# A change to a kernel

A Trainium2 kernel in raw Bass. Each change is traced through the code before it is run; then its result is given, and at the end why.

## The inputs

The reference program's inputs, by name, type and shape:

~~~text
x: float32 [128, 128, 128]
adj: int32 [128, 128, 128]
nodemask: float32 [128, 128]
L0_gnn_W: float32 [128, 128]
L0_gnn_a: float32 [32]
L1_gnn_W: float32 [128, 128]
L1_gnn_a: float32 [256, 1]
L2_gnn_W_fwd: float32 [128, 128]
L2_gnn_W_bwd: float32 [128, 128]
L2_gnn_W_loop: float32 [128, 128]
L2_gnn_Wg_fwd: float32 [128, 128]
L2_gnn_Wg_bwd: float32 [128, 128]
L2_gnn_Wg_loop: float32 [128, 128]
L2_gnn_b_fwd: float32 [39, 128]
L2_gnn_b_bwd: float32 [39, 128]
L2_gnn_b_loop: float32 [1, 128]
L2_gnn_bg_fwd: float32 [39, 128]
L2_gnn_bg_bwd: float32 [39, 128]
L2_gnn_bg_loop: float32 [1, 128]
L3_gnn_Wq: float32 [4, 128, 32]
L3_gnn_Wk: float32 [4, 128, 32]
L3_gnn_Wv: float32 [4, 128, 32]
L3_gnn_Wo: float32 [128, 128]
L3_gnn_bo: float32 [128]
~~~

## The kernel

This version passes the check below. Parts that the changes do not touch are left out, as marked.

~~~python
import math
import concourse.bass as bass
from concourse import mybir
from contextlib import ExitStack
F32 = mybir.dt.float32
BF16 = mybir.dt.bfloat16
I32 = mybir.dt.int32
ALU = mybir.AluOpType
ACT = mybir.ActivationFunctionType
AX_X = mybir.AxisListType.X
B = 128
N = 128
D = 128
EPS = 1e-5
NG = 4
T = B // NG
RING = 4
BANK = 512
LOOP0, LOOP1 = 2, 30
def need(eng, sem, value):
    if isinstance(value, int) and value <= 0:
        return
    eng.wait_ge(sem, value)
# ... lines 24 to 32 left out
def known(t):
    return isinstance(t, int)
def constants(nc, tsb, sem, sb, pb, c, k):
    k["ident"] = sb("ident", [N, N], F32)
# ... lines 37 to 58 left out
    if True:
# ... lines 60 to 72 left out
        loaded, cast, zeroed, made, mult = (sem(f"const_{n}") for n in ("loaded", "cast", "zeroed", "made", "mult"))
        summed, root = sem("const_summed"), sem("const_root")
        rowed = sem("const_rowed")
        loads = [(k["ident"], c["ident"]), (k["w0"], c["w0"]), (w0t, c["w0t"]), (w1, c["w1"]), (k["w1t"], c["w1t"]),
# ... lines 77 to 79 left out
        rows = 0
        with nc.Block() as block:
# ... lines 82 to 94 left out
            def _(dve):
# ... lines 96 to 103 left out
                for n, p in zip(("pick1", "pick2"), picks):
                    nc.vector.tensor_copy(k[n][:, :, :], p[:, :].rearrange("p (r o) -> p r o", o=1).to_broadcast([N, 4, N]))
                dve.wait_ge(loaded, 16 * len(loads))
                nc.vector.tensor_copy(k["identb"][:, :], k["ident"][:, :])
# ... lines 108 to 131 left out
                nc.vector.tensor_copy(k["wa1rep"][:, :], pb[0][:, 16:17].to_broadcast([D, N]))
# ... lines 133 to 139 left out
            @block.scalar
            def _(act):
                act.wait_ge(summed, 1)
                nc.scalar.activation(k["ebound"][:, :], pb[1][:, 0:2], ACT.Sqrt, scale=1.01 * D).then_inc(root, 1)
            @block.tensor
            def _(pe):
                pe.wait_ge(loaded, 16 * len(loads))
                pe.wait_ge(made, 1)
                nc.tensor.matmul(pb[0][:, 0:16], w0t[:, :], a0blk[:, :, :].rearrange("p e h -> p (e h)"), start=True, stop=True)
                nc.tensor.matmul(pb[0][:, 16:18], w1[:, :], a1c[:, :], start=True, stop=True)
# ... lines 150 to 161 stand in the diff
    xt = sb("xt0", [D, RING, NG, N], F32)
    adj = sb("adj0", [N, RING, NG, N], BF16)
    es = sb("es0", [N, RING, 66], F32)
    one = sb("one0", [N, 1], F32)
    parts = sb("parts0", [N, 2, 8, 32], BF16)
    rest = sb("rest0", [N, 8, 8], F32)
    top = sb("top0", [N, 2], F32)
    top1 = sb("top10", [1, 2], F32)
    rows = sb("rows0", [N, RING, 3 * N + 8], BF16)
# ... lines 171 to 181 stand in the diff
    with nc.Block() as block:
        @block.sync
        def _(sp):
            def load_xt(n, slot):
                need(sp, s["w"], n - 3)
                sp.dma_start(xt[:, slot, :, :], xt_dgn[:, bass.ds(n * NG, NG), :]).then_inc(xt_in[slot], 16)
            def load_x(n, slot):
                need(sp, s["y_out"], n - 3)
                sp.dma_start(xr[:, slot, :, :], x_ngd[:, bass.ds(n * NG, NG), :]).then_inc(x_in[slot], 16)
            for n in range(RING):
# ... lines 192 to 203 left out
        def _(pool):
            def load_adj(n, slot):
                need(pool, s["p"], NG * (n - 3))
                pool.dma_start(adj[:, slot, :, :], adjt[:, bass.ds(n * NG, NG), :]).then_inc(adj_in[slot], 16)
            def split(n, slot):
                e = es[:, slot, 0:64].rearrange("p (a r) -> p a r", r=8)
                c = parts[:, slot % 2]
                need(pool, s["es"], n + 1)
                need(pool, s["rt"], n - 1)
                nc.gpsimd.tensor_tensor(c[:, :, 0:8], e, one[:, :].rearrange("p (a r) -> p a r", a=1).to_broadcast([N, 8, 8]), ALU.mult).then_inc(s["hi"], 1)
                need(pool, s["hi"], n + 1)
                nc.gpsimd.tensor_tensor(rest[:, :, :], e, c[:, :, 0:8], ALU.subtract).then_inc(s["rest"], 1)
            def split_low(n, slot):
                c = parts[:, slot % 2]
                need(pool, s["rest"], n + 1)
                nc.gpsimd.tensor_tensor(c[:, :, 8:16], rest[:, :, :], one[:, :].rearrange("p (a r) -> p a r", a=1).to_broadcast([N, 8, 8]), ALU.mult).then_inc(s["mid"], 1)
# ... lines 220 to 226 stand in the diff
            for n in range(2):
                load_adj(n, n)
            nc.gpsimd.memset(one[:, :], 1.0)
            nc.gpsimd.memset(parts[:, :, :, 24:32], 0.0).then_inc(s["set"], 1)
            for n in range(3):
                split(n, n)
                split_low(n, n)
            def step(t, slot, lap):
                a2, a3, c0 = (slot + 2) % RING, (slot + 3) % RING, (slot - 1) % RING
                in2 = not known(t) or t + 2 < T
                in3 = not known(t) or t + 3 < T
                if in3:
                    split(t + 3, a3)
                if not known(t) or t >= 1:
                    residual(t - 1, c0, lap - (1 if slot == 0 else 0))
# ... lines 242 to 248 left out
        def _(act):
            def copy_e(n, slot):
                need(act, s["e"], n + 1)
                nc.scalar.copy(es[:, slot, :], E[:, 0:66]).then_inc(s["es"], 1)
            def bases(n, slot):
                need(act, s["es"], n + 3)
                need(act, s["q"], NG * (n - 1))
                sh = es[:, (slot + 2) % RING, 64:66]
                nc.scalar.activation(yv[:, slot % 2, :, hd].rearrange("p (a h) -> p a h", h=4),
                                     es[:, slot, 0:64].rearrange("p (a k h) -> p a k h", k=2, h=4)[:, :, 1, :], ACT.Exp,
                                     bias=sh[:, 1:2], scale=0.2).then_inc(s["b"], 1)
                nc.scalar.activation(floor[:, slot % 2:slot % 2 + 1], sh[:, 0:1], ACT.Exp).then_inc(s["floor"], 1)
            def evac_rows(n, slot):
                need(act, s["rt"], n + 1)
                nc.scalar.copy(rows[:, slot, 0:3 * N], E[:, 128:128 + 3 * N]).then_inc(s["rows"], 1)
# ... lines 264 to 269 stand in the diff
            copy_e(2, 2)
            bases(0, 0)
            exps(0, 0, 0)
            evac_rows(1, 1)
# ... lines 274 to 279 stand in the diff
                exps(t, 2, slot)
# ... lines 281 to 289 stand in the diff
                need(dve, s["es"], n + 1)
                nc.vector.reduce_max(top[:, slot % 2:slot % 2 + 1], es[:, slot, 0:64], AX_X).then_inc(s["top"], 1)
            def top_all(n, slot):
                need(dve, s["rows"], n + 1)
                nc.vector.reduce_max(top1[0:1, slot % 2:slot % 2 + 1], rows[0:1, slot, 2 * N:3 * N + 1], AX_X).then_inc(s["top1"], 1)
            def values(n, slot):
                need(dve, s["w"], n + 1)
                need(dve, s["b"], n + 1)
                y = yv[:, slot % 2]
                nc.vector.tensor_tensor(y[:, :, 0:hd], W[:, :].rearrange("p (r d) -> p r d", d=hd), y[:, :, hd:w].to_broadcast([N, NG * H, hd]),
                                        ALU.mult).then_inc(s["y"], 1)
            def weights(n, g, slot, lap):
                if g == 0:
                    need(dve, adj_in[slot], 16 * (lap + 1))
                    need(dve, s["floor"], n + 1)
                need(dve, s["ex"], NG * n + g + 1)
                need(dve, s["q"], NG * n + g - 1)
# ... lines 307 to 322 stand in the diff
                for g in range(NG):
                    at = n * NG + g
                    nc.vector.bn_stats(stats[:, bass.ds(at, 1), :].rearrange("p o d -> p (o d)"),
                                       yres[:, bass.ds(at, 1), :].rearrange("p o d -> p (o d)"))
# ... lines 327 to 334 stand in the diff
                    top_all(n, n)
            values(0, 0)
            def step(t, slot, lap):
# ... lines 338 to 344 stand in the diff
                weights(t, 2, slot, lap)
                if not known(t) or t + 2 < T:
# ... lines 347 to 357 stand in the diff
        def _(pe):
            def e_columns(n, slot, lap):
                need(pe, s["es"], n)
                need(pe, s["rows"], n - 1)
                if not known(n) or n < T:
                    need(pe, xt_in[slot], 16 * (lap + 1))
                    for g in range(NG):
                        ins = nc.tensor.matmul(e_ps[:, g * 16:(g + 1) * 16], xt[:, slot, g, :], k["wa0p"][:, :], start=True, stop=True,
                                               skip_group_check=True)
                if not known(n) or n >= 2:
                    need(pe, s["top1"], n - 1)
                    for a, weight in enumerate((weight_16, weight_02)):
                        ins = nc.tensor.matmul(b_col[:, a:a + 1], weight[:, :], top1[0:1, slot % 2:slot % 2 + 1], start=True, stop=True,
                                               skip_group_check=True)
                ins.then_inc(s["e"], 1)
            def e_rows(n, slot):
                need(pe, s["lo"], n + 1)
                need(pe, s["top"], n + 1)
                need(pe, s["es"], n + 2)
                for a in range(2):
                    nc.tensor.matmul(r_ps[:, a * N:(a + 1) * N], parts[:, slot % 2, 4 * a:4 * a + 4, :].rearrange("p a r -> p (a r)"),
                                     k["identb"][:, :], start=True, stop=True, skip_group_check=True)
                nc.tensor.matmul(b_row, top[:, slot % 2:slot % 2 + 1], k["ident"][:, :], start=True, stop=True,
                                 skip_group_check=True).then_inc(s["rt"], 1)
            def hidden(n, slot):
                need(pe, s["y"], n)
                for g in range(NG):
                    ins = nc.tensor.matmul(W[:, g * D:(g + 1) * D], xt[:, slot, g, :], k["w0"][:, :], start=True, stop=True)
                ins.then_inc(s["w"], 1)
            def scores(n, g, slot):
                kk = NG * n + g
                if g == 0:
                    need(pe, s["rows"], n + 1)
                need(pe, s["p"], kk - 1)
                at = [slice(32 * (2 * (g % 2) + half), 32 * (2 * (g % 2) + half) + 32) for half in range(2)]
                for half in range(2):
                    nc.tensor.matmul(S[g % 2][:, half * BANK:(half + 1) * BANK], rows[at[half], slot, g // 2 * N:(g // 2 + 1) * N],
                                     k["pick2"][at[half], :, :].rearrange("p h n -> p (h n)"), start=True, stop=False, skip_group_check=True)
                for h in range(4):
                    for half in range(2):
                        c = half * BANK + h * N
                        ins = nc.tensor.matmul(S[g % 2][:, c:c + N], k["pick1"][at[half], h, :], rows[at[half], slot, g // 2 * N:(g // 2 + 1) * N],
                                               start=False, stop=(h == 3), skip_group_check=True)
                ins.then_inc(s["s"], 1)
# ... lines 402 to 414 stand in the diff
            e_rows(0, 0)
            e_columns(2, 2, 0)
            hidden(0, 0)
            scores(0, 0, 0)
            scores(0, 1, 0)
            e_rows(1, 1)
            def step(t, slot, lap):
                a1, a2, a3, c0 = (slot + 1) % RING, (slot + 2) % RING, (slot + 3) % RING, (slot - 1) % RING
                in1 = not known(t) or t + 1 < T
                if not known(t) or t >= 1:
                    attend(t - 1, 3, c0)
                scores(t, 2, slot)
# ... lines 427 to 432 stand in the diff
                    e_rows(t + 2, a2)
# ... lines 434 to 444 stand in the diff
    v = sb(f"sv{L}", [N, B], F32)
    me, ve, mo, vo = (stats[:, :, n] for n in (1, 2, 4, 5))
    with nc.Block() as block:
        @block.vector
        def _(dve):
            nc.vector.tensor_tensor(mean[:, :], me, mo, ALU.add).then_inc(s["link"], 1)
            nc.vector.tensor_tensor(d[:, :], me, mo, ALU.subtract).then_inc(s["link"], 1)
            nc.vector.tensor_tensor(v[:, :], ve, vo, ALU.add).then_inc(s["link"], 1)
            dve.wait_ge(s["link"], 3)
# ... lines 454 to 459 left out
            nc.vector.reciprocal(rstd[:, :], v[:, :]).then_inc(s["link"], 1)
# ... lines 461 to 467 left out
def normalized(nc, dve, s, xr, yres, mean, rstd, n, slot):
    for g in range(NG):
        at = n * NG + g
        ins = nc.vector.tensor_scalar(xr[:, slot, g, :], yres[:, bass.ds(at, 1), :].rearrange("p o d -> p (o d)"),
                                      mean[:, bass.ds(at, 1)], rstd[:, bass.ds(at, 1)], ALU.subtract, ALU.mult)
    ins.then_inc(s["ln"], 1)
def single(nc, sb, sem, pb, k, yres, stats, mean, rstd, nmr, dmin, adjt):
    w, R8 = D + 1, 8
    XT, AB = pb[0], [pb[1], pb[6]]
    WE, Q = (pb.pair(b).rearrange("p (g f) -> p g f", g=NG)[:, :, 0:w] for b in (2, 4))
    xt = sb("xt1", [D, 2, NG * N], F32)
# ... lines 479 to 481 left out
    yv = sb("yv1", [N, 2, NG, w], F32)
    pp = sb("pp1", [N, 2, NG * N], F32)
    rec = sb("rec1", [N, 2, NG], F32)
    oo = sb("oo1", [N, 2, NG * D], F32)
    ee = sb("ee1", [N, 2, NG * D], F32)
    s = {n: sem(f"l1_{n}") for n in "ln xt_tr xt ab a we bc y p q rec dmin o e z y_out".split()}
    adj_in = [sem(f"l1_adj_in{r}") for r in range(R8)]
    end = 26
    def flat(at):
        return yres[:, bass.ds(at, 1), :].rearrange("p o d -> p (o d)")
    with nc.Block() as block:
        @block.gpsimd
        def _(pool):
            def load_adj(n, slot):
                need(pool, s["p"], n - 3)
                pool.dma_start(adj[:, slot, :, :], adjt[:, bass.ds(n * NG, NG), :]).then_inc(adj_in[slot], 16)
            def residual(n, slot):
                need(pool, s["z"], n + 1)
                nc.gpsimd.tensor_tensor(yres[:, bass.ds(n * NG, NG), :], oo[:, slot % 2].rearrange("p (g d) -> p g d", g=NG), xr[:, slot],
                                        ALU.add).then_inc(s["y_out"], 1)
            for n in range(3):
                load_adj(n, n)
            def step(t, slot, lap):
# ... lines 505 to 511 left out
        def _(act):
            def normalize(n, slot):
                need(act, s["y_out"], n - 5)
                for g in range(NG):
                    at = n * NG + g
                    ins = nc.scalar.activation(xr[:, slot, g, :], flat(at), ACT.Identity, bias=nmr[:, bass.ds(at, 1)], scale=rstd[:, bass.ds(at, 1)])
                ins.then_inc(s["ln"], 1)
            def evac_xt(n, slot):
                need(act, s["xt_tr"], n + 1)
                need(act, s["we"], n - 1)
                nc.scalar.copy(xt[:, slot % 2, :], XT[:, :]).then_inc(s["xt"], 1)
# ... lines 523 to 525 left out
            def column_exp(n, slot):
# ... lines 527 to 530 left out
                nc.scalar.activation(yv[:, slot % 2, :, D], e2, ACT.Exp, bias=k["mneg"][:, :]).then_inc(s["bc"], 1)
            def elu(n, slot):
                need(act, s["o"], n + 1)
                nc.scalar.activation(ee[:, slot % 2, :], oo[:, slot % 2, :], ACT.Exp, bias=k["minusone"][:, :]).then_inc(s["e"], 1)
# ... lines 535 to 545 left out
            def step(t, slot, lap):
# ... lines 547 to 559 left out
        def _(dve):
            def values(n, slot):
                need(dve, s["bc"], n + 1)
                y = yv[:, slot % 2]
                nc.vector.scalar_tensor_tensor(y[:, :, 0:D], WE[:, :, 0:D], 1.0, y[:, :, D:w].to_broadcast([N, NG, D]),
                                               ALU.add, ALU.mult).then_inc(s["y"], 1)
            def weights(n, slot, lap):
                need(dve, s["a"], n + 1)
                need(dve, adj_in[slot], 16 * (lap + 1))
                need(dve, s["q"], n - 1)
                for g in range(NG):
                    ins = nc.vector.scalar_tensor_tensor(pp[:, slot % 2, g * N:(g + 1) * N], AB[slot % 2][:, g * N:(g + 1) * N],
                                                         cc[:, slot % 2, g:g + 1], adj[:, slot, g, :], ALU.max, ALU.mult)
                ins.then_inc(s["p"], 1)
            def denominators(n, slot):
                need(dve, s["q"], n + 1)
                den = Q[:, :, D]
                nc.vector.reciprocal(rec[:, slot % 2], den).then_inc(s["rec"], 1)
                need(dve, s["dmin"], n)
                nc.vector.tensor_tensor(dmin[:, 0:NG], dmin[:, 0:NG], den, ALU.min).then_inc(s["dmin"], 1)
            def divide(n, slot):
                need(dve, s["rec"], n + 1)
                need(dve, s["y_out"], n - 1)
                nc.vector.tensor_tensor(oo[:, slot % 2, :].rearrange("p (g d) -> p g d", d=D), Q[:, :, 0:D],
                                        rec[:, slot % 2].rearrange("p (g o) -> p g o", o=1).to_broadcast([N, NG, D]),
                                        ALU.mult).then_inc(s["o"], 1)
            def elu(n, slot):
                need(dve, s["e"], n + 1)
                o = oo[:, slot % 2, :]
                nc.vector.scalar_tensor_tensor(o, ee[:, slot % 2, :], 1.0, o, ALU.min, ALU.max).then_inc(s["z"], 1)
            def statistics(n, slot):
                need(dve, s["y_out"], n + 1)
                for g in range(NG):
                    at = n * NG + g
                    nc.vector.bn_stats(stats[:, bass.ds(at, 1), :].rearrange("p o d -> p (o d)"), flat(at))
            values(0, 0)
            weights(0, 0, 0)
            def step(t, slot, lap):
                if not known(t) or t + 1 < T:
                    values(t + 1, (slot + 1) % R8)
                    weights(t + 1, (slot + 1) % R8, lap + (slot + 1) // R8)
# ... lines 601 to 605 left out
                divide(t, slot)
# ... lines 607 to 611 left out
        def _(pe):
            def transpose_x(n, slot):
                need(pe, s["ln"], n + 1)
                need(pe, s["xt"], n)
                for g in range(NG):
                    ins = nc.tensor.transpose(XT[:, g * N:(g + 1) * N], xr[:, slot, g, :], k["ident"][:, :])
                ins.then_inc(s["xt_tr"], 1)
            def expand(n, slot):
# ... lines 620 to 624 left out
                for g in range(NG):
                    ins = nc.tensor.matmul(WE[:, g, :], xt[:, slot % 2, g * N:(g + 1) * N], k["w1e"][:, :], start=True, stop=True,
                                           skip_group_check=True)
                ins.then_inc(s["we"], 1)
            def attend(n, slot):
# ... lines 630 to 632 left out
                for g in range(NG):
                    ins = nc.tensor.matmul(Q[:, g, :], pp[:, slot % 2, g * N:(g + 1) * N], yv[:, slot % 2, g, :],
# ... lines 635 to 648 left out
def relational(nc, sb, sem, pb, k, yres, stats, mean, rstd, adjbad, adj_mgn):
    PT, HG, O = pb[0], [pb.pair(1), pb.pair(3)], [pb[5], pb[6]]
    xr = sb("x2", [N, RING, NG, D], F32)
    xt = sb("xt2", [D, 2, NG, N], F32)
# ... lines 653 to 656 left out
    vp = [sb(f"v{p}2", [N, 2, NG, D], BF16) for p in ("hi", "mid", "lo")]
    sq = sb("sq2", [N, NG * N], BF16)
    s = {n: sem(f"l2_{n}") for n in "ln xt_tr xt hg tanh v vhi vrest vmid vlo o y_out y1 check".split()}
    adj_in = [sem(f"l2_adj_in{r}") for r in range(RING)]
    y1 = sb("y12", [N, NG, D], F32)
    with nc.Block() as block:
        @block.gpsimd
        def _(pool):
            def load_adj(n, slot):
                need(pool, s["o"], n - 3)
                need(pool, s["check"], n - 3)
                pool.dma_start(adj[:, slot, :, :], adj_mgn[:, bass.ds(n * NG, NG), :]).then_inc(adj_in[slot], 16)
            def rest(n, slot):
# ... lines 670 to 673 left out
            def low(n, slot):
# ... lines 675 to 689 left out
        def _(act):
            def evac_xt(n, slot):
                need(act, s["xt_tr"], n + 1)
                need(act, s["hg"], n - 1)
                nc.scalar.copy(xt[:, slot % 2].rearrange("p g n -> p (g n)"), PT[:, :]).then_inc(s["xt"], 1)
# ... lines 695 to 699 left out
            def high(n, slot):
                need(act, s["v"], n + 1)
                need(act, s["o"], n - 1)
                nc.scalar.copy(vp[0][:, slot % 2], vv[:, slot % 2]).then_inc(s["vhi"], 1)
            def mid(n, slot):
                need(act, s["vrest"], n + 1)
                nc.scalar.copy(vp[1][:, slot % 2], vrest[:, slot % 2]).then_inc(s["vmid"], 1)
            def check(n, slot, lap):
                need(act, adj_in[slot], 16 * (lap + 1))
                need(act, s["check"], n)
                nc.scalar.activation(sq[:, :], adj[:, slot].rearrange("p g n -> p (g n)"), ACT.Square, bias=k["minushalf"][:, :],
                                     accum_out=adjbad[:, bass.ds(n, 1)]).then_inc(s["check"], 1)
# ... lines 712 to 729 left out
        def _(dve):
# ... lines 731 to 739 left out
            def finish(n, slot):
                need(dve, s["o"], n + 1)
                nc.vector.scalar_tensor_tensor(yres[:, bass.ds(n * NG, NG), :], O[slot % 2].rearrange("p (g d) -> p g d", g=NG), 0.0,
                                               xr[:, slot, :, :], ALU.max, ALU.add).then_inc(s["y_out"], 1)
# ... lines 744 to 770 left out
                    ins = nc.tensor.transpose(PT[:, g * N:(g + 1) * N], xr[:, slot, g, :], k["ident"][:, :])
# ... lines 772 to 799 left out
def heads(nc, sb, sem, pb, k, yres, stats, mean, rstd, rsum, adjt):
    H, E = 4, 32
    SCALE = E ** -0.5
    LN40 = 40.0 * math.log(2.0)
    S = [pb[h] for h in range(H)]
    XV, QO, KD, WF = pb[4], pb[5], pb[6], pb[7]
    xr = sb("x3", [N, RING, NG, D], F32)
    xt = sb("xt3", [D, 2, NG * N], F32)
# ... lines 808 to 817 left out
    pp = sb("pp3", [N, 2, H, NG * N], F32)
# ... lines 819 to 824 left out
    rec = sb("rec3", [D, 2, NG * N], F32)
    on = sb("on3", [D, 2, NG * N], F32)
    s = {n: sem(f"l3_{n}") for n in ("set ln xt_tr xt q qt kk kt v va q2 k2 f fm frow f1 fall nb nota s p o den log rec on "
                                     "w y_out").split()}
    adj_in = [sem(f"l3_adj_in{r}") for r in range(RING)]
    with nc.Block() as block:
        @block.gpsimd
        def _(pool):
            def load_adj(n, slot):
                need(pool, s["nota"], n - 3)
                pool.dma_start(adj[:, slot, :].rearrange("p (g n) -> p g n", g=NG),
                               adjt[:, bass.ds(n * NG, NG), :]).then_inc(adj_in[slot], 16)
# ... lines 837 to 851 left out
        def _(act):
            def evac_xt(n, slot):
                need(act, s["xt_tr"], n + 1)
                need(act, s["v"], n - 1)
                nc.scalar.copy(xt[:, slot % 2, :], XV[:, :]).then_inc(s["xt"], 1)
            def evac_q(n, slot):
# ... lines 858 to 860 left out
                nc.scalar.copy(qt[:, slot % 2, :], QO[:, :]).then_inc(s["qt"], 1)
# ... lines 862 to 868 left out
            def reciprocals(n, slot):
# ... lines 870 to 874 left out
                nc.scalar.activation(rec[:, slot % 2, :], lden[:, :], ACT.Exp, scale=-1.0, bias=shift[:, :],
                                     accum_out=rsum[:, bass.ds(n, 1)]).then_inc(s["rec"], 1)
# ... lines 877 to 880 left out
            act.wait_ge(s["set"], 1)
# ... lines 882 to 893 left out
        def _(dve):
# ... lines 895 to 911 left out
            def bound(n, slot):
                need(dve, s["f"], n + 1)
                need(dve, s["frow"], n - 1)
                nc.vector.reduce_max(fm[:, slot % 2:slot % 2 + 1], WF[:, :], AX_X).then_inc(s["fm"], 1)
            def bound_max(n, slot):
                need(dve, s["frow"], n + 1)
                need(dve, s["fall"], n - 1)
                nc.vector.reduce_max(f1[0:1, slot % 2:slot % 2 + 1], frow, AX_X).then_inc(s["f1"], 1)
# ... lines 920 to 923 left out
            def divide(n, slot):
                need(dve, s["o"], n + 1)
                need(dve, s["rec"], n + 1)
                need(dve, s["w"], n - 1)
                nc.vector.tensor_tensor(on[:, slot % 2, :], QO[:, :], rec[:, slot % 2, :], ALU.mult).then_inc(s["on"], 1)
            def finish(n, slot):
                need(dve, s["w"], n + 1)
                nc.vector.tensor_tensor(yres[:, bass.ds(n * NG, NG), :], WF[:, :].rearrange("p (g d) -> p g d", g=NG),
                                        xr[:, slot, :, :], ALU.add).then_inc(s["y_out"], 1)
# ... lines 933 to 940 left out
            nc.vector.tensor_scalar(far[:, :], k["ident"][:, :], -2.0 ** 100, None, ALU.mult)
            nc.vector.memset(shift[:, :], LN40)
            nc.vector.memset(onesh[:, :], 1.0).then_inc(s["set"], 1)
# ... lines 944 to 947 left out
            def step(t, slot, lap):
                a1, a3, c0 = (slot + 1) % RING, (slot + 3) % RING, (slot - 1) % RING
# ... lines 950 to 973 left out
        def _(pe):
# ... lines 975 to 979 left out
                    ins = nc.tensor.transpose(XV[:, g * N:(g + 1) * N], xr[:, slot, g, :], k["ident"][:, :])
# ... lines 981 to 1000 left out
            def bound_row(n, slot):
                need(pe, s["fm"], n + 1)
                nc.tensor.matmul(frow, fm[:, slot % 2:slot % 2 + 1], k["ident"][:, :], start=True, stop=True).then_inc(s["frow"], 1)
# ... lines 1004 to 1006 left out
            def scores(n, slot):
# ... lines 1008 to 1013 left out
                for g in range(NG):
                    c = slice(g * N, (g + 1) * N)
                    for h in range(H):
                        r = slice(h * E, (h + 1) * E)
                        ins = nc.tensor.matmul(S[h][:, c], kt[r, slot % 2, c], qt[r, slot % 2, c], start=False, stop=(g == NG - 1),
                                               skip_group_check=True)
# ... lines 1020 to 1029 left out
            def denominators(n, slot):
                need(pe, s["kt"], min(n + 2, T) if known(n) else n + 2)
                for h in range(H):
                    ins = nc.tensor.matmul(KD[h * E:(h + 1) * E, :], onesh[:, :], pp[:, slot % 2, h, :], start=True, stop=True,
                                           skip_group_check=True)
                ins.then_inc(s["den"], 1)
# ... lines 1036 to 1051 left out
            pe.wait_ge(s["set"], 1)
            def step(t, slot, lap):
                a1, a2, c0 = (slot + 1) % RING, (slot + 2) % RING, (slot - 1) % RING
# ... lines 1055 to 1074 left out
def write_out(nc, sb, sem, yres, mean, rstd, out_ngd):
    xo = sb("xo", [N, RING, NG, D], F32)
    s = {n: sem(f"out_{n}") for n in ("ln",)}
    out_done = [sem(f"out_done{r}") for r in range(RING)]
    with nc.Block() as block:
# ... lines 1080 to 1088 left out
        def _(sp):
            with sp.Fori(0, T // RING) as i:
                for r in range(RING):
                    sp.wait_ge(s["ln"], i * RING + r + 1)
                    sp.dma_start(out_ngd[:, bass.ds((i * RING + r) * NG, NG), :], xo[:, r, :, :]).then_inc(out_done[r], 16)
            for r in range(RING):
                sp.wait_ge(out_done[r], 16 * (T // RING))
class General:
    def __init__(self, nc, sb, pb, k, c, out_ngd):
        self.nc, self.pb, self.k, self.c, self.out = nc, pb, k, c, out_ngd
# ... lines 1099 to 1103 left out
        self.xt = sb("g_xt", [D, N], F32)
# ... lines 1105 to 1123 left out
    def sems(self, sem, stage):
        self.own, self.operands, self.product, self.arguments, self.activated, self.loaded, self.stored = (
            sem(f"{stage}_{n}") for n in "own operands product arguments activated loaded stored".split())
        self.counts = dict.fromkeys(("own", "product", "activated"), 0)
    def link(self, ins):
        self.counts["own"] += 1
        ins.then_inc(self.own, 1)
        self.nc.vector.wait_ge(self.own, self.counts["own"])
# ... lines 1132 to 1139 left out
    def prepare(self, nc, tsb, sem):
        k, c = self.k, self.c
        self.sems(sem, "prepare")
# ... lines 1143 to 1170 left out
    def dve_softmax(self, dve, scores, slope, scale):
# ... lines 1172 to 1177 left out
        self.link(nc.vector.reduce_max(sm[:, 0:1], e[:, :], AX_X))
        self.by_act(nc.vector.tensor_scalar(e[:, :], e[:, :], sm[:, 0:1], None, ALU.subtract))
        self.link(nc.vector.tensor_tensor(e2[:, :], e2[:, :], self.mask[:, :], ALU.mult))
        self.link(nc.vector.reduce_sum(sm[:, 1:2], e2[:, :], AX_X))
        self.link(nc.vector.reciprocal(sm[:, 2:3], sm[:, 1:2]))
        self.by_pe(nc.vector.tensor_scalar(e2[:, :], e2[:, :], sm[:, 2:3], None, ALU.mult))
        self.by_pe(nc.vector.tensor_copy(self.pt[:, :], self.pb[2][:, 0:N]))
    def dve_norm(self, dve):
# ... lines 1186 to 1189 left out
        self.link(nc.vector.reciprocal(self.small[:, 2:3], bn[:, 7:8]))
# ... lines 1191 to 1199 left out
    def pe_softmax(self, pe, values, out):
        nc = self.nc
        self.pe_take(pe)
        self.pe_give(nc.tensor.transpose(self.pb[2][:, 0:N], self.e2[:, :], self.k["ident"][:, :]))
        self.pe_take(pe)
        self.pe_give(nc.tensor.matmul(out, self.pt[:, :], values, start=True, stop=True))
    def pe_transpose(self, pe, src):
        self.pe_take(pe)
        self.pe_give(self.nc.tensor.transpose(self.pb[0][:, 0:N], src[:, :], self.k["ident"][:, :]))
# ... lines 1209 to 1217 left out
    def front(self, nc, tsb, sem, g):
        k, c, pb = self.k, self.c, self.pb
        self.sems(sem, "front")
        self.taken = self.acted = 0
        layers = ((8, 16, 0, k["w0"]), (1, 128, 16, k["w1t"]))
        with nc.Block() as block:
            @block.sync
            def _(sp):
                for dst, src in ((self.adji, c["adj"]), (self.adjti, c["adjt"]), (self.x, c["x"]), (self.xt, c["xt"])):
                    sp.dma_start(dst[:, :], src[:, bass.ds(g, 1), :].rearrange("p o n -> p (o n)")).then_inc(self.loaded, 16)
            @block.vector
            def _(dve):
# ... lines 1230 to 1233 left out
                for H, hd, at, _ in layers:
                    if H == 1:
# ... lines 1236 to 1238 left out
                    for h in range(H):
                        self.by_pe(nc.vector.tensor_copy(self.wh[:, :], pb[1][:, 0:D]) if h == 0 else
                                   nc.vector.tensor_copy(self.y[:, (h - 1) * hd:h * hd], pb[3][:, 0:hd]))
                        self.dve_softmax(dve, pb[0][:, 0:N], 0.2, 1.0)
                    self.link(nc.vector.tensor_copy(self.y[:, (H - 1) * hd:H * hd], pb[3][:, 0:hd]))
                    if H == 1:
# ... lines 1245 to 1257 left out
            def _(act):
                for H, hd, at, _ in layers:
                    for h in range(H):
                        self.act_softmax(act)
                    if H == 1:
# ... lines 1263 to 1267 left out
            def _(pe):
                for H, hd, at, wm in layers:
                    self.pe_take(pe)
                    self.pe_give(nc.tensor.matmul(pb[1][:, 0:D], self.xt[:, :], wm[:, :], start=True, stop=True))
                    for h in range(H):
                        self.pe_take(pe)
                        nc.tensor.matmul(pb[0][:, 0:N], self.xt[:, :], self.wide[:, at + h, :], start=True, stop=False)
                        self.pe_give(nc.tensor.matmul(pb[0][:, 0:N], self.wide[:, at + H + h, :], self.xt[:, :], start=False, stop=True))
                        self.pe_softmax(pe, self.wh[:, h * hd:(h + 1) * hd], pb[3][:, 0:hd])
                    self.pe_transpose(pe, self.x)
                self.pe_take(pe)
                nc.tensor.matmul(pb[3][:, 0:2 * D], k["ones96"][:, :], k["bias2"][:, :], start=True, stop=False, skip_group_check=True)
                nc.tensor.matmul(pb[3][:, 0:2 * D], self.xt[:, :], k["w2"][:, :], start=False, stop=True, skip_group_check=True)
# ... lines 1281 to 1283 left out
                self.pe_give(nc.tensor.matmul(pb[4][:, 0:D], self.onehot[:, 0, :], self.val[:, 1, 0:D], start=True, stop=False,
                                              skip_group_check=True))
    def relation(self, nc, tsb, sem, r):
        pb = self.pb
        self.sems(sem, "relation")
        with nc.Block() as block:
            @block.vector
            def _(dve):
                nc.vector.tensor_scalar(self.onehot[:, 0, :], self.adjtf[:, :], self.rels[:, bass.ds(r, 1)], None, ALU.is_equal)
                nc.vector.tensor_scalar(self.onehot[:, 1, :], self.adjf[:, :], self.rels[:, bass.ds(r, 1)], None, ALU.is_equal)
# ... lines 1294 to 1303 left out
            def _(pe):
                nc.tensor.matmul(pb[5][:, :], self.k["onesf"][0:1, :], self.brows[0:1, bass.ds(r * (4 * D), 4 * D)],
                                 start=True, stop=True).then_inc(self.product, 1)
                pe.wait_ge(self.operands, 1)
                for e in range(2):
                    nc.tensor.matmul(pb[4][:, 0:D], self.onehot[:, e, :], self.val[:, e, 0:D], start=False, stop=False,
                                     skip_group_check=True)
    def back(self, nc, tsb, sem, g):
        k, pb = self.k, self.pb
        self.sems(sem, "back")
        self.taken = self.acted = 0
        H, E = 4, 32
        with nc.Block() as block:
            @block.vector
            def _(dve):
# ... lines 1319 to 1325 left out
                for h in range(H):
                    self.by_pe(nc.vector.tensor_copy(self.wh[:, :], pb[1][:, 2 * N:3 * N]) if h == 0 else
                               nc.vector.tensor_copy(self.y[:, (h - 1) * E:h * E], pb[3][:, 0:E]))
                    self.dve_softmax(dve, pb[0][:, 0:N], None, E ** -0.5)
                self.by_pe(nc.vector.tensor_copy(self.y[:, (H - 1) * E:H * E], pb[3][:, 0:E]))
# ... lines 1331 to 1334 left out
            def _(act):
                self.act_norm(act)
                for h in range(H):
# ... lines 1338 to 1340 left out
            def _(pe):
# ... lines 1342 to 1346 left out
                for h in range(H):
                    r = slice(h * E, (h + 1) * E)
                    self.pe_take(pe)
                    self.pe_give(nc.tensor.matmul(pb[0][:, 0:N], self.qt[r, :], self.kt[r, :], start=True, stop=True))
                    self.pe_softmax(pe, self.wh[:, r], pb[3][:, 0:E])
                self.pe_transpose(pe, self.y)
                self.pe_take(pe)
                nc.tensor.matmul(pb[3][:, 0:D], k["ones96"][:, :], k["bias3"][:, :], start=True, stop=False, skip_group_check=True)
                self.pe_give(nc.tensor.matmul(pb[3][:, 0:D], self.xt[:, :], k["w3ot"][:, :], start=False, stop=True, skip_group_check=True))
                self.pe_transpose(pe, self.x)
            @block.sync
            def _(sp):
# ... lines 1359 to 1367 stand in the diff
        def _(dve):
# ... lines 1369 to 1391 stand in the diff
            pe.wait_ge(s["col"], 1)
            nc.tensor.matmul(pb[0][0:1, 0:1], col[:, 0:1], k["onescol"][:, :], start=True, stop=True).then_inc(s["row"], 1)
class Banks:
    def __init__(self, ctx, nc):
        self.all = ctx.enter_context(nc.psum_tensor("banks", [N, 8 * BANK], F32))
    def __getitem__(self, n):
        return self.all[:, n * BANK:(n + 1) * BANK]
    def pair(self, n):
        return self.all[:, n * BANK:(n + 2) * BANK]
def build(nc, c, out_ngd):
    with ExitStack() as ctx:
        def sb(name, shape, dt):
            return ctx.enter_context(nc.sbuf_tensor(name, shape, dt))
        pb = Banks(ctx, nc)
        flag = sb("flag", [1, 1], I32)
        stats = sb("stats", [N, B, 6], F32)
        mean = sb("mean", [N, B], F32)
        rstd = sb("rstd", [N, B], F32)
        nmr = sb("nmr", [N, B], F32)
# ... lines 1411 to 1416 stand in the diff
            def sem(name):
                sems.append(nc.alloc_semaphore(name=name))
                return sems[-1]
            with ExitStack() as own:
                f(nc, lambda name, shape, dt: own.enter_context(nc.sbuf_tensor(name, shape, dt)), sem, *args)
            nc.clear_and_free_semaphores(sems)
            nc.all_engine_barrier()
# ... lines 1424 to 1430 stand in the diff
        phase(relational, pb, k, yres, stats, mean, rstd, adjbad, c["adj"])
        phase(row_statistics, 2, stats, mean, rstd)
# ... lines 1433 to 1439 stand in the diff
            nc.all_engine_barrier()
            general = General(nc, sb, pb, k, c, out_ngd)
            phase(general.prepare)
            with nc.Fori(0, B) as g:
                phase(general.front, g)
                with nc.Fori(0, 39) as r:
                    phase(general.relation, r)
                phase(general.back, g)
def kernel(**inputs):
# ... lines 1449 to 1453 left out
    lay = {
# ... lines 1455 to 1457 left out
        "adjt": i["adj"].transpose(2, 0, 1),
# ... lines 1459 to 1469 left out
        "ident": np.eye(N, dtype=np.float32),
# ... lines 1471 to 1483 left out
~~~

## The check

Each version is built for the chip and then run in the instruction-level simulator with its race detector on. The run must end, and the outputs must be finite and agree with the reference within bounds. A version can fail by a data race, a semaphore race, a deadlock, NaN or inf, wrong values, a read of memory that it has not written, or a refusal by the build. The simulator fills memory that was never written with NaN and refuses most reads of bytes that still belong to an earlier tile.

## Change 1, to the kernel above

~~~diff
--- before.py
+++ after.py
@@ -150,12 +150,12 @@
                 nc.tensor.matmul(pb[0][:, D:2 * D], wl[:, :], wgt[:, :], start=True, stop=True).then_inc(mult, 1)
                 pe.wait_ge(made, 8)
                 nc.tensor.matmul(pb[1][:, 0:2], ones[:, :], wsq[:, :], start=True, stop=True).then_inc(summed, 1)
-def multi(nc, sb, sem, pb, k, yres, stats, dmin, x_ngd, xt_dgn, adjt):
+def multi(nc, sb, sem, pb, k, yres, stats, dmin, rall, x_ngd, xt_dgn, adjt):
     H, hd = 8, D // 8
     w = hd + 1
     S = [pb.pair(0), pb.pair(2)]
-    Q = pb.pair(4).rearrange("p (b f) -> p b f", b=2)[:, :, 0:2 * H * w].rearrange("p b (r w) -> p b r w", w=w)
-    W, E = pb[6], pb[7]
+    O, X, W, E = pb[4], pb[5], pb[6], pb[7]
+    q_ps = X[:, :].rearrange("p (r w) -> p r w", w=32)
     e_ps, b_col = E[:, 0:64], E[:, 64:66]
     r_ps, b_row = E[:, 128:128 + 2 * N], E[0:1, 128 + 2 * N:128 + 3 * N]
     xr = sb("x0", [N, RING, NG, D], F32)
@@ -171,11 +171,11 @@
     floor = sb("floor0", [N, 2], F32)
     yv = sb("yv0", [N, 2, NG * H, w], F32)
     pp = sb("pp0", [N, 2, H, N], F32)
-    rec = sb("rec0", [N, 2, 2, 2 * H], F32)
+    ot = sb("ot0", [N, 2, BANK], F32)
     oo = sb("oo0", [N, 2, NG * D], F32)
     weight_16 = sb("w160", [1, N], F32)
     weight_02 = sb("w020", [1, N], F32)
-    names = "set e es hi rest mid lo top rt top1 floor b rows w y s ex p q rec dmin o y_out".split()
+    names = "set e es hi rest mid lo top rt top1 floor b rows w y s ex p q ot tr rec o y_out".split()
     s = {n: sem(f"l0_{n}") for n in names}
     xt_in, x_in, adj_in = ([sem(f"l0_{n}{r}") for r in range(RING)] for n in ("xt_in", "x_in", "adj_in"))
     end = 26
@@ -220,7 +220,7 @@
                 need(pool, s["mid"], n + 1)
                 nc.gpsimd.tensor_tensor(c[:, :, 16:24], rest[:, :, :], c[:, :, 8:16], ALU.subtract).then_inc(s["lo"], 1)
             def residual(n, slot, lap):
-                need(pool, s["o"], n + 1)
+                need(pool, s["o"], 2 * n + 2)
                 need(pool, x_in[slot], 16 * (lap + 1))
                 nc.gpsimd.tensor_tensor(yres[:, bass.ds(n * NG, NG), :], oo[:, slot % 2].rearrange("p (g d) -> p g d", g=NG), xr[:, slot],
                                         ALU.add).then_inc(s["y_out"], 1)
@@ -264,6 +264,10 @@
             def exps(n, g, slot):
                 need(act, s["s"], NG * n + g + 1)
                 nc.scalar.activation(S[g % 2][:, :], S[g % 2][:, :], ACT.Exp, bias=es[:, (slot + 2) % RING, 64:65], scale=0.8).then_inc(s["ex"], 1)
+            def evac_sums(n, a):
+                need(act, s["q"], NG * n + 2 * a + 2)
+                need(act, s["tr"], 2 * n + a - 1)
+                nc.scalar.copy(ot[:, a, :], O[:, :]).then_inc(s["ot"], 1)
             copy_e(0, 0)
             copy_e(1, 1)
             evac_rows(0, 0)
@@ -274,6 +278,8 @@
             def step(t, slot, lap):
                 a1, a2, a3 = (slot + 1) % RING, (slot + 2) % RING, (slot + 3) % RING
                 exps(t, 1, slot)
+                if not known(t) or t >= 1:
+                    evac_sums(t - 1, 1)
                 if not known(t) or t + 1 < T:
                     copy_e(t + 3, a3)
                     bases(t + 1, a1)
@@ -281,9 +287,11 @@
                 exps(t, 3, slot)
                 if not known(t) or t + 2 < T:
                     evac_rows(t + 2, a2)
+                evac_sums(t, 0)
                 if not known(t) or t + 1 < T:
                     exps(t + 1, 0, a1)
             steps(act, step, end)
+            evac_sums(T - 1, 1)
         @block.vector
         def _(dve):
             def top_lanes(n, slot):
@@ -307,16 +315,13 @@
                 nc.vector.scalar_tensor_tensor(pp[:, g % 2], S[g % 2][:, :].rearrange("p (h n) -> p h n", n=N),
                                                floor[:, slot % 2:slot % 2 + 1], adj[:, slot, g:g + 1, :].to_broadcast([N, H, N]),
                                                ALU.max, ALU.mult).then_inc(s["p"], 1)
-            def divide(n, slot):
-                need(dve, s["q"], NG * n + NG)
-                den = Q[:, :, :, hd]
-                nc.vector.reciprocal(rec[:, slot % 2], den).then_inc(s["rec"], 1)
-                need(dve, s["dmin"], n + 1)
-                low = dmin[:, :].rearrange("p (b r) -> p b r", b=2)
-                nc.vector.tensor_tensor(low, low, den, ALU.min).then_inc(s["dmin"], 1)
-                need(dve, s["rec"], n + 1)
-                nc.vector.tensor_tensor(oo[:, slot % 2].rearrange("p (b r d) -> p b r d", b=2, d=hd), Q[:, :, :, 0:hd],
-                                        rec[:, slot % 2].rearrange("p b (r o) -> p b r o", o=1).to_broadcast([N, 2, 2 * H, hd]),
+            def divide(n, slot, a):
+                need(dve, s["tr"], 2 * n + a + 1)
+                rec = rall[:, bass.ds(n * 2 + a, 1), :]
+                nc.vector.reciprocal(rec, q_ps[:, :, hd].rearrange("p (o r) -> p o r", o=1)).then_inc(s["rec"], 1)
+                need(dve, s["rec"], 2 * n + a + 1)
+                nc.vector.tensor_tensor(oo[:, slot % 2, a * 2 * D:(a + 1) * 2 * D].rearrange("p (r d) -> p r d", d=hd), q_ps[:, :, 0:hd],
+                                        rec.rearrange("p o (r w) -> p (o r) w", w=1).to_broadcast([N, 2 * H, hd]),
                                         ALU.mult).then_inc(s["o"], 1)
             def statistics(n, slot):
                 need(dve, s["y_out"], n + 1)
@@ -327,8 +332,9 @@
             nc.vector.memset(weight_16[:, :], -1.6)
             nc.vector.memset(weight_02[:, :], -0.2)
             nc.vector.memset(rows[:, :, 3 * N:3 * N + 8], 0.0)
+            nc.vector.memset(O[:, :], 0.0)
             nc.vector.memset(E[:, :], 0.0).then_inc(s["set"], 1)
-            nc.vector.memset(dmin[:, :], 1.0).then_inc(s["dmin"], 1)
+            nc.vector.memset(dmin[:, :], 1.0)
             for n in range(3):
                 top_lanes(n, n)
                 if n < 2:
@@ -338,7 +344,7 @@
                 a1, a2, a3, c0, c1 = (slot + 1) % RING, (slot + 2) % RING, (slot + 3) % RING, (slot - 1) % RING, (slot - 2) % RING
                 weights(t, 0, slot, lap)
                 if not known(t) or t >= 1:
-                    divide(t - 1, c0)
+                    divide(t - 1, c0, 1)
                 weights(t, 1, slot, lap)
                 if not known(t) or t + 1 < T:
                     values(t + 1, a1)
@@ -347,11 +353,12 @@
                     top_all(t + 2, a2)
                 if not known(t) or t + 3 < T:
                     top_lanes(t + 3, a3)
-                weights(t, 3, slot, lap)
                 if not known(t) or t >= 2:
                     statistics(t - 2, c1)
+                divide(t, slot, 0)
+                weights(t, 3, slot, lap)
             steps(dve, step, end)
-            divide(T - 1, (T - 1) % RING)
+            divide(T - 1, (T - 1) % RING, 1)
             statistics(T - 2, (T - 2) % RING)
             statistics(T - 1, (T - 1) % RING)
         @block.tensor
@@ -402,13 +409,21 @@
             def attend(n, g, slot):
                 if g == 0:
                     need(pe, s["y"], n + 1)
-                    need(pe, s["o"], n)
+                if g % 2 == 0:
+                    need(pe, s["ot"], 2 * n + g // 2)
                 need(pe, s["p"], NG * n + g + 1)
-                p = pp[:, g % 2]
-                for h in range(H):
-                    ins = nc.tensor.matmul(Q[:, g // 2, (g % 2) * H + h, :], p[:, h, :], yv[:, slot % 2, g * H + h, :], start=True, stop=True,
-                                           skip_group_check=True)
+                for half in range(2):
+                    c = (2 * (g % 2) + half) * N
+                    for h in range(4):
+                        ins = nc.tensor.matmul(O[32 * h:32 * h + w, c:c + N], yv[:, slot % 2, g * H + 4 * half + h, :], pp[:, g % 2, 4 * half + h, :],
+                                               start=True, stop=True, skip_group_check=True)
                 ins.then_inc(s["q"], 1)
+            def turn(n, a):
+                need(pe, s["ot"], 2 * n + a + 1)
+                need(pe, s["o"], 2 * n + a)
+                for c in range(4):
+                    ins = nc.tensor.transpose(X[:, c * N:(c + 1) * N], ot[:, a, c * N:(c + 1) * N], k["ident"][:, :])
+                ins.then_inc(s["tr"], 1)
             pe.wait_ge(s["set"], 2)
             e_columns(0, 0, 0)
             e_columns(1, 1, 0)
@@ -427,6 +442,8 @@
                 if in1:
                     e_columns(t + 3, a3, lap + (slot + 3) // RING)
                     hidden(t + 1, a1)
+                if not known(t) or t >= 1:
+                    turn(t - 1, 1)
                 attend(t, 0, slot)
                 scores(t, 3, slot)
                 if not known(t) or t + 2 < T:
@@ -434,11 +451,13 @@
                 attend(t, 1, slot)
                 if in1:
                     scores(t + 1, 0, a1)
+                turn(t, 0)
                 attend(t, 2, slot)
                 if in1:
                     scores(t + 1, 1, a1)
             steps(pe, step, end)
             attend(T - 1, 3, (T - 1) % RING)
+            turn(T - 1, 1)
 def row_statistics(nc, sb, sem, L, stats, mean, rstd, nmr=None):
     s = {n: sem(f"st{L}_{n}") for n in ("var", "root", "link")}
     d = sb(f"sd{L}", [N, B], F32)
@@ -1359,9 +1378,9 @@
                 sp.wait_ge(self.operands, 3 * H + 5)
                 sp.dma_start(self.out[:, bass.ds(g, 1), :].rearrange("p o d -> p (o d)"), self.x[:, :]).then_inc(self.stored, 16)
                 sp.wait_ge(self.stored, 16)
-def verdict(nc, sb, sem, pb, k, dmin, adjbad, rsum, flag):
+def verdict(nc, sb, sem, pb, k, dmin, adjbad, rsum, rall, flag):
     s = {n: sem(f"flag_{n}") for n in ("own", "col", "row")}
-    col = sb("flag_col", [N, 9], F32)
+    col = sb("flag_col", [N, 11], F32)
     row = sb("flag_row", [1, 1], F32)
     with nc.Block() as block:
         @block.vector
@@ -1369,23 +1388,26 @@
             nc.vector.tensor_reduce(col[:, 0:1], dmin[:, :], AX_X, ALU.min).then_inc(s["own"], 1)
             nc.vector.reduce_max(col[:, 1:2], adjbad[:, :], AX_X).then_inc(s["own"], 1)
             nc.vector.reduce_max(col[:, 2:3], rsum[:, :], AX_X).then_inc(s["own"], 1)
+            nc.vector.reduce_max(col[:, 9:10], rall[:, :, :].rearrange("p a r -> p (a r)"), AX_X).then_inc(s["own"], 1)
             nc.vector.reduce_sum(col[:, 6:7], k["ebound"][:, :], AX_X).then_inc(s["own"], 1)
-            dve.wait_ge(s["own"], 4)
+            dve.wait_ge(s["own"], 5)
             nc.vector.tensor_scalar(col[:, 3:4], col[:, 0:1], 1e-28, None, ALU.is_ge).then_inc(s["own"], 1)
             nc.vector.tensor_scalar(col[:, 4:5], col[:, 1:2], NG * N / 4, None, ALU.is_le).then_inc(s["own"], 1)
             nc.vector.tensor_scalar(col[:, 5:6], col[:, 2:3], 1e28, None, ALU.is_le).then_inc(s["own"], 1)
             nc.vector.tensor_scalar(col[:, 7:8], col[:, 6:7], 100.0, None, ALU.is_le).then_inc(s["own"], 1)
             nc.vector.tensor_scalar(col[:, 8:9], k["ebound"][:, 1:2], 42.0, None, ALU.is_le).then_inc(s["own"], 1)
-            dve.wait_ge(s["own"], 9)
+            nc.vector.tensor_scalar(col[:, 10:11], col[:, 9:10], 1e28, None, ALU.is_le).then_inc(s["own"], 1)
+            dve.wait_ge(s["own"], 11)
             nc.vector.tensor_tensor(col[:, 0:1], col[:, 3:4], col[:, 4:5], ALU.mult).then_inc(s["own"], 1)
             nc.vector.tensor_tensor(col[:, 1:2], col[:, 7:8], col[:, 8:9], ALU.mult).then_inc(s["own"], 1)
-            dve.wait_ge(s["own"], 11)
-            nc.vector.tensor_tensor(col[:, 0:1], col[:, 0:1], col[:, 5:6], ALU.mult).then_inc(s["own"], 1)
-            dve.wait_ge(s["own"], 12)
-            nc.vector.tensor_tensor(col[:, 0:1], col[:, 0:1], col[:, 1:2], ALU.mult).then_inc(s["col"], 1)
+            nc.vector.tensor_tensor(col[:, 2:3], col[:, 5:6], col[:, 10:11], ALU.mult).then_inc(s["own"], 1)
+            dve.wait_ge(s["own"], 14)
+            nc.vector.tensor_tensor(col[:, 0:1], col[:, 0:1], col[:, 1:2], ALU.mult).then_inc(s["own"], 1)
+            dve.wait_ge(s["own"], 15)
+            nc.vector.tensor_tensor(col[:, 0:1], col[:, 0:1], col[:, 2:3], ALU.mult).then_inc(s["col"], 1)
             dve.wait_ge(s["row"], 1)
             nc.vector.tensor_copy(row[:, :], pb[0][0:1, 0:1]).then_inc(s["own"], 1)
-            dve.wait_ge(s["own"], 13)
+            dve.wait_ge(s["own"], 16)
             nc.vector.tensor_scalar(flag[:, :], row[:, :], float(N), None, ALU.is_lt)
         @block.tensor
         def _(pe):
@@ -1411,6 +1433,7 @@
         dmin = sb("dmin", [N, 32], F32)
         adjbad = sb("adjbad", [N, T], F32)
         rsum = sb("rsum", [N, T], F32)
+        rall = sb("rall", [N, 2 * T, 16], F32)
         k = {}
         def phase(f, *args):
             sems = []
@@ -1424,7 +1447,7 @@
         phase(constants, sb, pb, c, k)
         fast = ExitStack()
         yres = fast.enter_context(nc.sbuf_tensor("yres", [N, B, D], F32))
-        phase(multi, pb, k, yres, stats, dmin, c["x"], c["xt"], c["adjt"])
+        phase(multi, pb, k, yres, stats, dmin, rall, c["x"], c["xt"], c["adjt"])
         phase(row_statistics, 0, stats, mean, rstd, nmr)
         phase(single, pb, k, yres, stats, mean, rstd, nmr, dmin, c["adjt"])
         phase(row_statistics, 1, stats, mean, rstd)
@@ -1433,7 +1456,7 @@
         phase(heads, pb, k, yres, stats, mean, rstd, rsum, c["adjt"])
         phase(row_statistics, 3, stats, mean, rstd)
         phase(write_out, yres, mean, rstd, out_ngd)
-        phase(verdict, pb, k, dmin, adjbad, rsum, flag)
+        phase(verdict, pb, k, dmin, adjbad, rsum, rall, flag)
         fast.close()
         some = nc.values_load(flag[0:1, 0:1], min_val=0, max_val=1)
         with nc.If(some > 0):
~~~

### Trace

1. Hunks in order.
   - `multi` gains `rall`. `Q` (banks 4 and 5) becomes `O` = bank 4 and `X` = bank 5, and `q_ps` views X as 16 groups of 32.
   - `rec0` goes and `ot0` [N, 2, 512] F32 comes. Semaphore `dmin` goes; `ot` and `tr` come.
   - `residual` waits `o` at `2 * n + 2`.
   - ACT gains `evac_sums`, placed in the step and after it.
   - `divide` is per half `a` and writes its reciprocals into `rall`.
   - DVE prologue: O is zeroed and the dmin memset loses its increment.
   - DVE step: `divide(t - 1, c0, 1)` early; `statistics(t - 2)` then `divide(t, slot, 0)` before `weights(t, 3)`.
   - PE: `attend` is transposed, and `turn` is added.
   - `verdict`: two more columns, with new counts. `build`: `rall` [N, 64, 16] and call arguments.

2. Shapes of `attend`. Stationary `yv[:, slot % 2, g * H + 4 * half + h, :]` is [128, 17] and moving `pp[:, g % 2, 4 * half + h, :]` is [128, 128], so the result is [17, 128]. The destination `O[32 * h:32 * h + w, c:c + N]` starts at partition 0, 32, 64 or 96, each a legal column tile. Column c is 0/128 for even g and 256/384 for odd g, so every output stays in one 2 KiB bank. All use the full 128 rows, so no two different row tiles write one bank. The Trainium skill (PSUM) reserves the row-tile collision for that case and allows different column tiles. The sum is sum_j yv[j, w] pp[j, i], the transpose of the old product.

3. Does `start=True` damage the neighbouring blocks? By the PSUM page, `first_mm` clears bits over bank × quadrant, not data, and each product here is one complete matmul. The 256 columns of g=0 keep their data while g=1 runs. Nothing accumulates onto a cleared bit.

4. Partitions 17..31 of each quadrant of O are never matmul outputs, yet `nc.scalar.copy(ot[:, a, :], O[:, :])` reads all 128. Who wrote them? `nc.vector.memset(O[:, :], 0.0)`, ahead of the E memset that increments `set`. PE waits `set` at 2, which needs both the DVE and the Pool increment, and ACT reaches O only through `q`. DVE is strict FIFO, and the increment sits on a later, equally wide DVE memset, as with the `rows` memset. A matmul leaves inactive partitions' data untouched, so the zeros last for all 32 trips. Closed by that memset.

5. Index map of `turn`. Transposing block c puts ot partition 32h+j at X column 128c+32h+j, hence r = 4c+h and word j. With c = 2(g%2)+half, r = 8(g%2)+4half+h = (g%2)H+head. The denominator is j = 16 = `hd`. The output `oo[..., a*2*D:(a+1)*2*D]` is 256 wide, 16 groups of 16, and `residual` reads it as g = 2a + r//8. The map agrees. ot, ident and X are F32, and the four transposes fill X completely, so X needs no memset.

6. `divide` operands. Reciprocal output is [N, 1, 16] from a strided PSUM view [N, 1, 16]. The product reads one PSUM tensor and one SBUF tensor, within the one-PSUM-input rule. `rec` merges to [N, 16, 1] and broadcasts to [N, 16, 16]. Index `n * 2 + a` runs 0..63 in a 64-row tensor. The same-engine read after write is covered: the (2n+a+1)th reciprocal raises `rec` to the awaited value.

7. O handoff. `attend` for g=0 waits `ot` ≥ 2n and for g=2 waits 2n+1; `evac_sums(n, a)` waits `q` ≥ 4n+2a+2.
   - n=0: attends 0 and 1 give q=2, the copy gives ot=1, then attend(0, 2) writes.
   - n=5: attend(5, 0) waits ot=10, the copy of (4, 1), count 2·4+1+1=10.
   - n=31: the last copy waits q=128 and gives ot=64.
   PE and ACT are never in bank 4 together.

8. ot and X reuse. The copy into ot[:, a] waits `tr` ≥ 2n+a-1, which is turn(n-1, a). For n=5, a=0 that is 9, and turn(4, 0) is the ninth. `turn` waits `o` ≥ 2n+a, the divide before it, while `divide` waits `tr` ≥ 2n+a+1. turn(0, 0) needs no wait; turn(0, 1) waits o=1. Bank 5 is exclusive. The `o` increment is on the second DVE reader of X, and that reader has waited for the first.

9. Can oo be overwritten before Pool reads it? divide(t, 0) writes slot t%2, last read by residual(t-2). The moved `statistics(t - 2, c1)` waits y_out ≥ t-1 just before it. divide(t-1, 1) in step t writes slot (t-1)%2, last read by residual(t-3), covered by statistics(t-3) in step t-1. At t=2, y_out ≥ 1 covers residual(0). The epilogue's divide(31, 1) is covered by statistics(29) in step 31. The move of statistics is what closes this.

10. Deadlock, middle trip t=5.
   - PE: attend(4, 3) waits p=20, the previous DVE step's last entry. scores(5, 2) waits p=21: weights(5, 0), needing ex=21 from ACT step 4 and q=19 from attend(4, 2).
   - turn(4, 1) waits ot=10. ACT's copy sits behind exps(5, 1), whose s=22 was issued in PE step 4. It also waits o=9, from divide(4, 0) in DVE step 4.
   - DVE divide(4, 1) waits tr=10, ahead of weights(5, 1) on DVE. scores(5, 3) needs p=22, and PE issues turn(4, 1) before it. No cycle.
   - values(6) needs hidden(6), which PE issues before turn(4, 1), and bases(6), which waits q=20 only.

11. Second half of t=5.
   - e_rows(7) waits for copy_e(8), top_lanes(7) and Pool's `lo`=8. Pool's earlier residual(3) needs o=8, met by divide(3, 1) in DVE step 4.
   - attend(5, 1) gives q=22. ACT does exps(5, 3), evac_rows(7), evac_sums(5, 0). scores(5, 3) and e_rows(7) both precede attend(5, 1) on PE, so ot=11 arrives.
   - turn(5, 0) also needs o=10. divide(5, 0) waits tr=11, and statistics(3) before it waits y_out=4, residual(3). weights(5, 3) follows and needs q=22.
   - attend(5, 2) waits p=23, from weights(5, 2), ahead of divide(5, 0). scores(6, 0), before turn(5, 0), waits p=23 as well. scores(6, 1) waits p=24, from weights(5, 3), which needs nothing later on PE.
   No cycle.

12. Ends. At t=0 the `t >= 1` parts are skipped and turn(0, 0) gets evac_sums(0, 0). At t=31, evac_sums(31, 0) is unconditional. PE then does attend(31, 3) and turn(31, 1), ACT evac_sums(31, 1), DVE divide(31, 1), reaching o=64; residual(31) waits 64. Loop trips have t ≥ 2, so symbolic waits are never negative.

13. `verdict`. Five reductions give own=5. Six comparisons give 11, and three products give 14: columns 0, 1, 2 are rewritten after their readers finished. The next product gives 15; the last raises `col`. The copy gives 16, as awaited. All three products reach column 0. dmin is still 1.0 in columns the next layer does not touch, and phases are separated by a barrier. Every rall row is written by the 64 divides. A zero denominator gives inf, which fails `is_le` 1e28 and selects the general path.

14. Space: ot0 and rall add 4096 bytes each per partition, rec0 frees 256. The total cannot be formed because constants and General allocations are left out. Printed buffers in `multi` (yres 65536, x0 and xt0 8192 each, pp0 8192, others 4352 or less) suggest ample room. Semaphores grow by one.

15. Weighing: no fault found. The riskiest new access is the ACT read of all 128 partitions of O, closed by the O memset ahead of `set`. Next is oo under divide(t, 0), closed by the moved statistics wait. What remains is a builder objection to a 17-wide stationary at a column tile, or unseen space. The forecast is a pass.

Verdict before the run: it passes the check (chance of passing: 88 in 100).

### Result

The version passed the check. It also gave the right result on a Trainium2 chip.

## Why change 1 passed

A near version failed with a data race:

~~~text
RaceCondition: Single-core race (core 0)
WRITE(oo0) without proper synchronization with prior op READ(oo0) which is Pool instruction #198, but this WRITE is only synchronized with Pool instructions through #196.
Prior Instruction I-519 :  PL TensorTensor wait:S[l0_x_in0]>=128 out=[dt.float32@yres_set+14336:[[16384, 128], [1, 512]]] in=[dt.float32@oo0_set:[[1024, 128], [1, 512]], dt.float32@x0_set:[[2048, 128], [1, 512]]] op=AluOpType.add  update:S[l0_y_out]++1
[cut]
~~~

From that version to this one:

~~~diff
--- before.py
+++ after.py
@@ -354,8 +354,8 @@
                 if not known(t) or t + 3 < T:
                     top_lanes(t + 3, a3)
+                if not known(t) or t >= 2:
+                    statistics(t - 2, c1)
                 divide(t, slot, 0)
                 weights(t, 3, slot, lap)
-                if not known(t) or t >= 2:
-                    statistics(t - 2, c1)
             steps(dve, step, end)
             divide(T - 1, (T - 1) % RING, 1)
~~~

The place most easily broken is `oo`, which has two slots. `divide(t, slot, 0)` writes slot t%2 within step t, and its last reader is Pool's `residual(t - 2)`. `divide` waits only for `tr` and `rec`, and neither is raised by Pool. While t + 2 < T, `tr` may carry an indirect cover: PE issues `turn(t, 0)` after `e_rows(t + 2)`, which waits for Pool's `lo`. That depends on left-out lines, and it is gone at t=30, where no `e_rows` is issued. The cover for every trip is the wait in `statistics(t - 2, c1)`, `need(dve, s["y_out"], n + 1)`, that is `y_out` ≥ t-1, placed just before `divide(t, slot, 0)` on the same in-order queue.

The near version ran `statistics` after `weights(t, 3)`. Its message names the Pool read: `yres_set+14336` is 28·512 and `x_in0` ≥ 128 is lap 7, so this is `residual(28)`, reading `oo` slot 0. The write is `divide(30, 2, 0)`: only `divide` writes `oo`, and the other half, `divide(30, 2, 1)`, comes in step 31 after the wait in `statistics(28)`. Before `divide(30, 2, 0)` the last wait of DVE on `y_out` was in `statistics(27)`, for `y_out` ≥ 28, which reaches `residual(27)` and not `residual(28)`. The moved lines raise that to 29.

In the kernel before the change, `divide(t - 1, c0)` wrote a slot last read by `residual(t - 3)`, and `statistics(t - 3)` at the end of step t-1 covered it. Dividing the first half one step earlier used up that margin. The rule comes from the code and the message: a slot last read by another engine needs, before it is reused, a wait that covers that read.

The trace in hindsight. The forecast was right. Step 9 decided it: it named the moved `statistics` as what protects `oo`, and the near version's message confirms exactly that. Step 15 ranked this second, behind the memset of O, although step 4 closes that one correctly. Step 10 is false in "bases(6), which waits q=20 only": `need(act, s["es"], n + 3)` also asks for `es` ≥ 9, from `copy_e(8)`. That copy stands before it on ACT, and `e_columns(8)` precedes `turn(4, 1)` on PE, so no cycle follows. Step 11 rested on left-out lines for where Pool runs `split_low`. Step 14 left the space total open; the pass settles that, along with the build's view of the 17-wide outputs.

To carry over. When part of a stage moves one step earlier over a double-buffered tile, recompute for each write which wait already issued on that queue covers the slot's last reader, including waits that belong to an unrelated helper such as `statistics`.
